# A change to a kernel

A Trainium2 kernel in Tile for eight cores. Each change is traced through the code before it is run; then its result is given, and at the end why.

## The kernel

This version passes the check below. Parts that the changes do not touch are left out, as marked.

~~~python
import contextlib
import numpy as np
import ml_dtypes
import concourse.bass as bass
from concourse import mybir
from concourse.dve_ops import TENSOR_TENSOR_REDUCE
from concourse.libnrt import CoreAddress, logical_to_physical_core_id
from concourse.replica_groups import get_dma_mask_from_physical
A = mybir.AluOpType
F = mybir.ActivationFunctionType
AX = mybir.AxisListType
f32 = mybir.dt.float32
f16 = mybir.dt.float16
bf16 = mybir.dt.bfloat16
GROUPS = [list(range(8))]
C8 = ("core_a", "core_b", "hbm")
def input_shard_spec():
    return {
        "x": (C8, None, None),
        "ctx_1024": (C8, None, None),
        "mask_Bx1x1xS2_ff0": (C8, None, None, None),
        "L1_ffn_gate_up_proj": (C8, None, None),
        "L1_ffn_down_proj": (C8, None, None),
    }
def _consts():
    p = np.arange(128)[:, None]
    c = np.arange(128)[None, :]
    ident = (p == c).astype(np.float32)
    kmask = 0.25 * (p // 16 == np.arange(8)[None, :])
    m2 = ((p >= 64) == (np.arange(32)[None, :] >= 16)).astype(np.float32)
    ind = np.zeros((128, 8, 128), np.float32)
    for j in range(8):
        ind[:, j, :] = -1.0 * ((p < 96) & (p % 32 == 1 + 2 * j + (c >= 64)))
    ones = np.ones((128, 128), np.float32)
    tri = (p < c).astype(np.float32)
    return np.concatenate([ident, kmask, m2, ind.reshape(128, -1), ones, tri], 1).astype(ml_dtypes.bfloat16)
def kernel(tc, ins, outs):
    nc = tc.nc
    out = outs[0]
    cst = nc.inline_tensor(_consts(), name="cst_tab")
    iot = nc.inline_tensor(np.arange(1, 1025, dtype=np.float16)[None, :], name="iota_tab")
    NCST = cst.shape[1]
    with tc.tile_pool(name="wp", bufs=1) as wp, tc.tile_pool(name="sp", bufs=1) as sp, \
            tc.tile_pool(name="tp", bufs=2) as tp, contextlib.ExitStack() as front:
        ps = front.enter_context(tc.tile_pool(name="ps", bufs=2, space=bass.MemoryType.PSUM))
        order = {}
        def seq(i):
            e = i.ins.engine
            if e in order:
                tc.add_manual_dep(i.ins, order[e].ins.name, mybir.DependencyInfo(mybir.DependencyClass.NoSync, mybir.DependencyReason.DATA))
            order[e] = i
            return i
        class InOrder:
            def __init__(self, eng):
                self.eng = eng
            def __getattr__(self, name):
                f = getattr(self.eng, name)
                return lambda *a, **k: seq(f(*a, **k))
        V, S, T, G = InOrder(nc.vector), InOrder(nc.scalar), InOrder(nc.tensor), InOrder(nc.gpsimd)
        def psS(dt=f32, n=1024):
            return ps.tile([128, n], dt, name="psS", tag="S", bufs=2)
        def psA(dt=f32, n=512):
            return ps.tile([128, n], dt, name="psA", tag="a", bufs=3)
        def psW(dt=f32, n=512):
            return ps.tile([128, n], dt, name="psW", tag="w", bufs=1)
        S.preload_act_table_set("natural_log_exp_and_others")
        wz = sp.tile([128, 512], bf16, name="wz", tag="jk2")
        V.memset(wz[:], 0.0)
        wzp = psW()
        for _ in range(7):
            T.matmul(wzp[:], lhsT=wz[:, 0:128], rhs=wz[:], start=True, stop=True)
        xb = sp.tile([128, 4, 256], bf16, name="xb", tag="xh", bufs=3)
        xsrc = ins["x"].rearrange("b (p j) d -> p (b j) d", p=128)
        nc.sync.dma_start(out=xb[:, 0:2], in_=xsrc[:, 0:2])
        nc.sync.dma_start(out=xb[:, 2:4], in_=xsrc[:, 2:4])
        ck = sp.tile([128, 168], bf16, name="ck")
        nc.scalar.dma_start(out=ck[:], in_=cst[:, 0:168])
        cx = sp.tile([64, 256], bf16, name="cx")
        nc.sync.dma_start(out=cx[:], in_=ins["ctx_1024"].rearrange("b k d -> (b k) d"))
        wraw = [sp.tile([128, 4, 2, 256], bf16, name="wraw0", tag="wr0"), sp.tile([128, 6, 2, 256], bf16, name="wraw1", tag="wr1")]
        wtr = sp.tile([128, 4, 2, 256], bf16, name="wtr", tag="wtr")
        slots = {"L0_xattn_wk": (0, 0), "L0_xattn_wq": (0, 1), "L0_xattn_wv": (0, 2), "L0_xattn_wo": (0, 3), "L0_ffn_w_block": (1, 4),
                 "L1_xattn_Wk": (1, 0), "L1_xattn_Wq": (1, 1), "L1_xattn_Wv": (1, 2), "L1_xattn_Wo": (1, 3)}
        def load_w(name, eng):
            a, b = slots[name]
            t = wraw[a][:, b]
            eng.dma_start(out=t, in_=ins[name].rearrange("(a p) d -> p a d", p=128))
            return t
        def load_col(name, eng):
            t = wp.tile([128, 2], bf16, name="c_" + name)
            eng.dma_start(out=t[:], in_=ins[name].rearrange("(a p) -> p a", p=128))
            return t
        def load_row(name, eng):
            t = wp.tile([128, 256], bf16, name="r_" + name)
            eng.dma_start(out=t[:], in_=ins[name][:].unsqueeze(0).to_broadcast([128, 256]))
            return t
        def load_row1(name, eng):
            t = wp.tile([1, 256], bf16, name="r_" + name)
            eng.dma_start(out=t[:], in_=ins[name][:].unsqueeze(0))
            return t
        wk0 = load_w("L0_xattn_wk", nc.scalar)
        wq0 = load_w("L0_xattn_wq", nc.scalar)
        bk0 = load_col("L0_xattn_bk", nc.sync)
        bq0 = load_col("L0_xattn_bq", nc.sync)
        gur = sp.tile([128, 16, 256], bf16, name="gur", tag="pT", bufs=2)
        gsrc = ins["L1_ffn_gate_up_proj"].rearrange("e (a p) d -> p (e a) d", p=128)
        nc.sync.dma_start(out=gur[:, 0:8], in_=gsrc[:, 0:8])
        nc.sync.dma_start(out=gur[:, 8:16], in_=gsrc[:, 8:16])
        wv0 = load_w("L0_xattn_wv", nc.sync)
        wo0 = load_w("L0_xattn_wo", nc.sync)
        ck2 = sp.tile([128, NCST - 168], bf16, name="ck2")
        nc.sync.dma_start(out=ck2[:], in_=cst[:, 168:NCST])
        mk = sp.tile([128, 64], bf16, name="mk")
        nc.sync.dma_start(out=mk[:], in_=ins["mask_Bx1x1xS2_ff0"].rearrange("b o q k -> (b o q) k").to_broadcast([128, 64]))
        bv0 = load_row1("L0_xattn_bv", nc.sync)
        bo0 = load_row1("L0_xattn_bo", nc.sync)
        wr = load_row("L0_ffn_w_router", nc.sync)
        wk1 = load_w("L1_xattn_Wk", nc.sync)
        bk1 = load_row1("L1_xattn_bk", nc.sync)
        wb = load_w("L0_ffn_w_block", nc.sync)
        wq1 = load_w("L1_xattn_Wq", nc.sync)
        bq1 = load_col("L1_xattn_bq", nc.sync)
        gw = sp.tile([8, 256], bf16, name="gw")
        nc.sync.dma_start(out=gw[:], in_=ins["L1_ffn_gate_w"][:, :])
        wo1 = load_w("L1_xattn_Wo", nc.sync)
        bo1 = load_row("L1_xattn_bo", nc.sync)
        wv1 = load_w("L1_xattn_Wv", nc.sync)
        bv1 = load_row1("L1_xattn_bv", nc.sync)
        x1 = sp.tile([128, 4, 256], f32, name="x1", tag="xf", bufs=5)
        dnr = sp.tile([128, 2, 1024], bf16, name="dnr", tag="xf", bufs=5)
        nc.sync.dma_start(out=dnr[:], in_=ins["L1_ffn_down_proj"].rearrange("e (a p) d -> p (e a) d", p=128))
        iota = sp.tile([128, 1024], f16, name="iota")
        nc.sync.dma_start(out=iota[:], in_=iot[:, :].to_broadcast([128, 1024]))
        identb = ck[:, 0:128]
        kmask = ck[:, 128:136]
        m2 = ck[:, 136:168]
        ind = ck2[:, 0:1024].rearrange("p (j c) -> p j c", j=8)
        ones = ck2[:, 1024:1152]
        tri = ck2[:, 1152:1280]
        eps = sp.tile([128, 1], f32, name="eps")
        V.memset(eps[:], 1e-5)
        msb = []
        for L in range(2):
            msb.append([])
            for h in range(2):
                t = sp.tile([128, 2, 128], bf16, name="ms%d%d" % (L, h))
                G.memset(t[:], 0.0)
                if L:
                    G.memset(t[:, :, 0:65:32], 1.0)
                msb[-1].append(t)
        ident16 = sp.tile([128, 128], f16, name="ident16")
        ident32 = sp.tile([128, 128], f32, name="ident32")
        m2f = sp.tile([128, 2], f32, name="m2f")
        G.tensor_copy(ident16[:], identb)
        G.tensor_copy(m2f[:], m2[:, 0:32:16])
        def cols_f32(b, name):
            t = sp.tile([128, 2], f32, name=name)
            G.tensor_copy(t[:], b[:])
            return t
        def evac(eng, dst, src):
            if eng is S:
                S.copy(dst, src)
            else:
                eng.tensor_copy(dst, src)
        def transpose_w(w, o, eng, pt):
            for k in range(2):
                for a in range(2):
                    T.transpose(pt[:, k * 256 + a * 128:k * 256 + (a + 1) * 128], w[:, a, k * 128:(k + 1) * 128], identb)
            if eng is not None:
                evac(eng, o.rearrange("p a d -> p (a d)"), pt[:])
        def k_mm(wkT, pk):
            for hh in range(2):
                for k in range(2):
                    T.matmul(pk[:, hh * 64:hh * 64 + 64], lhsT=wkT[:, k, hh * 128:(hh + 1) * 128], rhs=cT[:, k, 0, :], start=(k == 0), stop=(k == 1))
        def spread(kbd, hh, kt, eng):
            eng.tensor_tensor(kbd[:, hh], kt.unsqueeze(1).to_broadcast([128, 8, 64]), kmask.unsqueeze(2).to_broadcast([128, 8, 64]), op=A.mult)
        def prep_v(wvT, bv, pv):
            for k in range(2):
                T.matmul(pv[:, 0:256], lhsT=cT[:, k].rearrange("p r c -> p (r c)"), rhs=wvT[:, k, :], start=(k == 0), stop=False)
            T.matmul(pv[:, 0:256], lhsT=ones[0:1, :], rhs=bv[:], start=False, stop=True)
            return pv
        def place_v(L, pv, eng):
            vbd = wp.tile([128, 8, 34], f16, name="vbd%d" % L)
            G.tensor_copy(vbd[:, :, 32:34], m2[:, 0:32:16].unsqueeze(1).to_broadcast([128, 8, 2]))
            for i in range(2):
                o, src = vbd[:, :, i * 16:(i + 1) * 16], pv[:, 0:256].rearrange("p (j c) -> p j c", j=8)[:, :, i * 16:(i + 1) * 16]
                if eng is S:
                    S.activation(o, src, F.Copy, scale=m2f[:, i:i + 1])
                else:
                    eng.tensor_scalar(o, src, m2f[:, i:i + 1], None, A.mult)
            return vbd
        def stats(x, h, mv, o=0):
            sts = []
            for j in (2 * h - o, 2 * h + 1 - o):
                sts.append(tp.tile([128, 6], f32, name="st", bufs=4))
                V.bn_stats(sts[-1][:], x[:, j, :])
            for i in range(2):
                V.bn_aggr(mv[:, 2 * h + i, :], sts[i][:])
        def psO():
            return psS(f32, 512)[:].rearrange("p (j d) -> p j d", j=2)
        def rstd(mv, rs, a, b):
            S.activation(rs[:, a:b], mv[:, a:b, 1], F.Ln, bias=eps[:])
            S.activation(rs[:, a:b], rs[:, a:b], F.Exp, scale=-0.5)
        def nbias(mv, rs, nb, a, b):
            V.scalar_tensor_tensor(nb[:, a:b], mv[:, a:b, 0], -1.0, rs[:, a:b], A.mult, A.mult)
        def ln_tiles(name):
            return (sp.tile([128, 4, 2], f32, name="mv" + name), sp.tile([128, 4], f32, name="rs" + name),
                    sp.tile([128, 4], f32, name="nb" + name))
        def apply(o, x, rs, nb, j, eng, o_=0):
            src = x[:, j - o_, :]
            if eng is S:
                S.activation(o[:, j, :], src, F.Identity, bias=nb[:, j:j + 1], scale=rs[:, j:j + 1])
            else:
                eng.tensor_scalar(o[:, j, :], src, rs[:, j:j + 1], nb[:, j:j + 1], A.mult, A.add)
        def to_T(xn, o, h, eng):
            pt = psA(f16, 512)
            for k in range(2):
                for i in range(2):
                    T.transpose(pt[:, k * 256 + i * 128:k * 256 + (i + 1) * 128], xn[:, 2 * h + i, k * 128:(k + 1) * 128], ident16[:])
            evac(eng, o[:, :, h * 256:(h + 1) * 256], pt[:].rearrange("p (k c) -> p k c", k=2))
        def q_half(wqT, xT, qT, bqf, h, eng=V):
            pq = (psW() if h else psA(), psA())
            for hh in range(2):
                for k in range(2):
                    T.matmul(pq[hh][:, 0:256], lhsT=wqT[:, k, hh * 128:(hh + 1) * 128], rhs=xT[:, k, h * 256:(h + 1) * 256], start=(k == 0), stop=(k == 1))
            S.activation(qT[:, 0, h * 256:(h + 1) * 256], pq[0][:, 0:256], F.Identity, bias=bqf[:, 0:1])
            if eng is S:
                S.activation(qT[:, 1, h * 256:(h + 1) * 256], pq[1][:, 0:256], F.Identity, bias=bqf[:, 1:2])
            else:
                V.tensor_scalar(qT[:, 1, h * 256:(h + 1) * 256], pq[1][:, 0:256], bqf[:, 1:2], None, A.add)
        def mask_mm(mrow):
            sc = psS()
            for hh in range(2):
                T.matmul(sc[:, hh * 512:(hh + 1) * 512], lhsT=ones, rhs=mrow, start=True, stop=False)
            return sc
        def score_mm(sc, qT, kbd, j, start):
            for hh in range(2):
                T.matmul(sc[:, hh * 512:(hh + 1) * 512], lhsT=qT[:, hh, j * 128:(j + 1) * 128], rhs=kbd[:, hh].rearrange("p h k -> p (h k)"), start=start, stop=True)
        def scores(qT, kbd, mrow, j):
            sc = psS() if mrow is None else mask_mm(mrow)
            score_mm(sc, qT, kbd, j, mrow is None)
            return sc
        def rowmax(o, sc):
            V.tensor_reduce(o, sc[:].rearrange("p (h k) -> p h k", h=16), axis=AX.X, op=A.max)
        def warm(n):
            pt = psW()
            for _ in range(n):
                T.matmul(pt[:], lhsT=ones, rhs=ck2[:, 0:512], start=True, stop=True)
        def max_T(ms, mT, h, eng):
            pm = psA(bf16, 512)
            for i in range(2):
                T.transpose(pm[:, i * 128:(i + 1) * 128], ms[:, i, :], identb)
            evac(eng, mT[:, h * 256:(h + 1) * 256], pm[:, 0:256])
        def exps(kbd, qT, indL, mT, pT, h, hh):
            sT = psS()
            for i in range(4):
                o = sT[:, i * 256:(i + 1) * 256]
                T.matmul(o, lhsT=kbd[:, hh, 2 * i:2 * i + 2, :].rearrange("p h k -> p (h k)"), rhs=qT[:, hh, h * 256:(h + 1) * 256], start=True, stop=False)
                T.matmul(o, lhsT=indL[:, hh * 4 + i, :], rhs=mT[:, h * 256:(h + 1) * 256], start=False, stop=True)
            S.activation(pT[:, hh * 4:hh * 4 + 4, :].rearrange("p a c -> p (a c)"), sT[:], F.Exp)
        def pv_mm(pT, vbd, i):
            pc = psA()
            for jp in range(8):
                T.matmul(pc[:, jp * 34:(jp + 1) * 34], lhsT=pT[:, jp, i * 128:(i + 1) * 128], rhs=vbd[:, jp, :], start=True, stop=True)
            return pc[:, 0:272].rearrange("p (j c) -> p j c", j=8)
        def normalise(pcs, cn, h):
            rds = []
            for i in range(2):
                rds.append(tp.tile([128, 8, 2], f32, name="rdn"))
                V.reciprocal(rds[i][:], pcs[i][:, :, 32:34])
            for i in range(2):
                V.tensor_tensor(cn[:, 2 * h + i, :].rearrange("p (j s c) -> p j s c", j=8, s=2), pcs[i][:, :, 0:32].rearrange("p j (s c) -> p j s c", s=2), rds[i][:].unsqueeze(3).to_broadcast([128, 8, 2, 16]), op=A.mult)
        def o_mm(cT_, woT, po, h):
            for i in range(2):
                for hh in range(2):
                    T.matmul(po[:, i, :], lhsT=cT_[:, hh, (2 * h + i) * 128:(2 * h + i + 1) * 128], rhs=woT[:, hh, :], start=False, stop=(i + hh == 2))
        mine = sp.tile([128, 4096], bf16, name="mine", tag="pT", bufs=2)
        mind = sp.tile([128, 2048], bf16, name="mind", tag="xf", bufs=5)
        every = sp.tile([128, 8, 4096], bf16, name="every", tag="every", bufs=1)
        everd = sp.tile([128, 8, 2048], bf16, name="everd")
        def expert_T(n, pt, eng):
            if n < 4:
                for k in range(2):
# ... lines 284 to 298 left out
        cc = moe.enter_context(tc.collective(replica_groups=GROUPS, shared_outs=[every[:], everd[:]], sems=3))
        def send(n, dst, src):
            inc = cc.remote_dma_broadcast_einops(dst, src, remote_sem=cc.sems[n], repeat="R p f -> S p R f")
            seq(cc.triggers[-1])
            return inc
        xn0 = sp.tile([128, 4, 256], f16, name="xn0", tag="xh", bufs=3)
        xT0 = sp.tile([128, 2, 512], f16, name="xT0", tag="xT", bufs=2)
# ... lines 306 to 310 left out
        pt = psA(bf16, 512)
        for k in range(2):
            T.transpose(pt[:, k * 128:k * 128 + 64], cx[:, k * 128:(k + 1) * 128], identb[0:64, 0:64])
        cT = sp.tile([128, 2, 2, 64], bf16, name="cT")
# ... lines 315 to 326 left out
        kbd0 = wp.tile([128, 2, 8, 64], f16, name="kbd0")
        kts = [sp.tile([128, 64], f32, name="kt%d" % i) for i in range(2)]
# ... lines 329 to 335 left out
        qT0 = sp.tile([128, 2, 512], f16, name="qT0", tag="qT", bufs=1)
# ... lines 337 to 342 left out
        mf = sp.tile([128, 64], f32, name="mf")
        mh = sp.tile([128, 3, 64], bf16, name="mh")
        mr = sp.tile([128, 64], bf16, name="mr")
        ind1 = sp.tile([128, 8, 128], bf16, name="ind1")
# ... lines 347 to 359 left out
        mT0 = sp.tile([128, 512], bf16, name="mT0", tag="mT")
# ... lines 361 to 368 left out
        pT0 = [sp.tile([128, 8, 256], f16, name="pT0%d" % h, tag="pTh", bufs=2) for h in range(2)]
# ... lines 370 to 373 left out
        gst = sp.tile([8, 6], f32, name="gst")
        gmv = sp.tile([8, 2], f32, name="gmv")
        V.bn_stats(gst[:], gw[:])
        wst = sp.tile([128, 6], f32, name="wst")
        wmv = sp.tile([128, 2], f32, name="wmv")
# ... lines 379 to 381 left out
        gwc = sp.tile([8, 256], f32, name="gwc")
        wrc = sp.tile([128, 256], f32, name="wrc")
# ... lines 384 to 388 left out
        gwT = sp.tile([128, 2, 16], f16, name="gwT")
        wgT = sp.tile([128, 2, 16], f16, name="wgT")
        gtmp = sp.tile([128, 2, 16], f32, name="gtmp")
        gt2 = sp.tile([128, 2, 16], f32, name="gt2")
        wo1T = wraw[1][:, 5]
        def gate_prep1():
            pg = psW()
            for k in range(2):
                T.transpose(pg[:, k * 8:k * 8 + 8], gwc[:, k * 128:(k + 1) * 128], ident32[0:8, 0:8])
            S.copy(gtmp[:, :, 0:8], pg[:, 0:16].rearrange("p (k c) -> p k c", k=2))
            G.tensor_copy(gwT[:, :, 0:8], gtmp[:, :, 0:8])
            G.tensor_tensor(gwT[:, :, 8:16], gtmp[:, :, 0:8], gwT[:, :, 0:8], op=A.subtract)
        def gate_prep2(eng):
            pg = psW()
            for f in range(2):
                for k in range(2):
                    T.matmul(pg[:, f * 16:(f + 1) * 16], lhsT=wo1T[:, k, f * 128:(f + 1) * 128], rhs=gwT[:, k, :], start=(k == 0), stop=(k == 1))
            evac(eng, gt2[:], pg[:, 0:32].rearrange("p (k c) -> p k c", k=2))
            G.tensor_tensor(gt2[:, :, 0:8], gt2[:, :, 0:8], gt2[:, :, 8:16], op=A.add)
            G.tensor_copy(wgT[:, :, 0:8], gt2[:, :, 0:8])
            G.tensor_tensor(wgT[:, :, 8:16], gt2[:, :, 0:8], wgT[:, :, 0:8], op=A.subtract)
        cn0 = sp.tile([128, 4, 256], f16, name="cn0", tag="xh", bufs=3)
        cTx0 = sp.tile([128, 2, 512], f16, name="cTx0", tag="cTx", bufs=1)
        def residual0(po, h):
            T.matmul(po[:], lhsT=ones[0:1, :], rhs=bo0[:].unsqueeze(1).to_broadcast([1, 2, 256]), start=True, stop=False)
            for i in range(2):
                T.matmul(po[:, i, :], lhsT=identb, rhs=xb[:, 2 * h + i, :], start=False, stop=False)
        def router(j):
            jk = tp.tile([128, 256], bf16, name="jk", bufs=2)
            V.scalar_tensor_tensor(jk[:], x1[:, j, :], 1.0, wrc[:], A.mult, A.mult, accum_out=raw[:, j:j + 1])
        raw = sp.tile([128, 4], f32, name="raw")
        scr = sp.tile([128, 4], f32, name="scr")
        mv1, rs1, nb1 = ln_tiles("f")
        kbd1 = wp.tile([128, 2, 8, 64], f16, name="kbd1")
# ... lines 423 to 437 left out
        kt1 = sp.tile([128, 2, 64], f32, name="kt1")
# ... lines 439 to 451 left out
        xn1h = sp.tile([128, 4, 256], f16, name="xn1h", tag="xh", bufs=3)
        xT1 = sp.tile([128, 2, 512], f16, name="xT1", tag="xT", bufs=2)
        v1 = sp.tile([128, 4, 256], f32, name="v1", tag="xf", bufs=5)
        ges = [sp.tile([128, 2, 256], f32, name="ge%d" % h, tag="ge%d" % h) for h in range(2)]
# ... lines 456 to 463 left out
        def spread_scores(h):
            for j in (2 * h, 2 * h + 1):
                T.transpose(pb[:, j * 128:(j + 1) * 128], scr[:, j:j + 1].to_broadcast([128, 128]), ident32[:])
        def block(h):
            ph = psS(f32, 512)
            for i in range(2):
                j = h * 2 + i
                for k in range(2):
                    T.matmul(ph[:, i * 256:(i + 1) * 256], lhsT=xT1[:, k, j * 128:(j + 1) * 128], rhs=wb[:, k, :], start=(k == 0), stop=(k == 1))
            return ph
        def v1_add(j):
            G.tensor_tensor(v1[:, j, :], x1[:, j, :], xn1h[:, j, :], op=A.add)
        def ge_sub(j):
            G.tensor_tensor(ges[j // 2][:, j % 2, :], ges[j // 2][:, j % 2, :], xn1h[:, j, :], op=A.subtract)
# ... lines 478 to 504 left out
        rank = sp.tile([128, 4], f32, name="rank")
        sel = sp.tile([128, 4], f32, name="sel")
        def ranks(h, between=lambda: None):
            for j in (2 * h, 2 * h + 1):
                if j % 2:
                    between()
                jk2 = sp.tile([128, 512], bf16, name="jk2%d" % j, tag="jk2" if j % 2 else "jk3")
                V.tensor_scalar(jk2[:], pb[:], scr[:, j:j + 1], 0.0, A.is_gt, A.add, accum_out=rank[:, j:j + 1])
            V.tensor_scalar(sel[:, 2 * h:2 * h + 2], rank[:, 2 * h:2 * h + 2], 383.5, None, A.is_lt)
        ranks(0)
        warm(2)
        x2 = sp.tile([128, 4, 256], f32, name="x2", tag="xf", bufs=5)
        mv2, rs2, nb2 = ln_tiles("a1")
        def merge(j):
            V.scalar_tensor_tensor(x2[:, j, :], ges[j // 2][:, j % 2, :], sel[:, j:j + 1], v1[:, j, :], A.mult, A.add)
# ... lines 520 to 522 left out
        xr1 = sp.tile([128, 4, 256], f32, name="xr1", tag="xf", bufs=5)
        x3 = sp.tile([128, 4, 256], f32, name="x3", tag="xf", bufs=5)
        xn2 = sp.tile([128, 4, 256], f16, name="xn2", tag="xh", bufs=3)
        xT2 = sp.tile([128, 2, 512], f16, name="xT2", tag="xT", bufs=2)
        hl = sp.tile([128, 2, 4, 256], f16, name="hl", tag="pT", bufs=2)
        mrow = mr[:].unsqueeze(1).to_broadcast([128, 8, 64])
        def split_residual(j):
            G.tensor_tensor(xr1[:, j, :], x2[:, j, :], bo1[:], op=A.add)
            G.tensor_copy(hl[:, 0, j, :], xr1[:, j, :])
            G.tensor_tensor(hl[:, 1, j, :], xr1[:, j, :], hl[:, 0, j, :], op=A.subtract)
# ... lines 533 to 545 left out
        qT1 = sp.tile([128, 2, 512], f16, name="qT1", tag="qT", bufs=1)
# ... lines 547 to 560 left out
        mx = [sp.tile([128, 2, 16], f32, name="mx%d" % h) for h in range(2)]
        r1 = [sp.tile([128, 2, 16], f32, name="r1%d" % h) for h in range(2)]
        def split_max(h):
            ms = msb[1][h]
            G.tensor_copy(ms[:, :, 1:17], mx[h][:])
            G.tensor_tensor(r1[h][:], mx[h][:], ms[:, :, 1:17], op=A.subtract)
            G.tensor_copy(ms[:, :, 33:49], r1[h][:])
            G.tensor_tensor(ms[:, :, 65:81], r1[h][:], ms[:, :, 33:49], op=A.subtract)
        for j in range(4):
            split_residual(j)
# ... lines 571 to 573 left out
        xhl = [sp.tile([128, 2, 2, 256], f16, name="xhl%d" % h, tag="ge%d" % h) for h in range(2)]
        def residual_T(h, part, eng, pt):
            for k in range(2):
                for i in range(2):
                    T.transpose(pt[:, k * 256 + i * 128:k * 256 + (i + 1) * 128], hl[:, part, 2 * h + i, k * 128:(k + 1) * 128], ident16[:])
            evac(eng, xhl[h][:, part].rearrange("p k c -> p (k c)"), pt[:])
        mT1 = sp.tile([128, 512], bf16, name="mT1", tag="mT")
        sc.append(scores(qT1, kbd1, mrow, 2))
        rowmax(mx[1][:, 0, :], sc[2])
        residual_T(0, 0, S, psW(f16, 512))
        sc.append(scores(qT1, kbd1, mrow, 3))
        inc2 = send(2, everd[:], mind[:])
        max_T(msb[1][0], mT1, 0, S)
# ... lines 587 to 589 left out
        pT1 = [sp.tile([128, 8, 256], f16, name="pT1%d" % h, tag="pTh", bufs=2) for h in range(2)]
# ... lines 591 to 600 left out
        def residual1(h):
            po.append(psO())
            for part in range(2):
                T.matmul(po[h][:], lhsT=ident16[:], rhs=hl[:, part, 2 * h:2 * h + 2, :], start=(part == 0), stop=False)
        residual1(0)
        cn1 = sp.tile([128, 4, 256], f16, name="cn1", tag="xh", bufs=3)
        cTx1 = sp.tile([128, 2, 512], f16, name="cTx1", tag="cTx", bufs=1)
        lg = sp.tile([128, 4, 8], f32, name="lg")
        top = sp.tile([128, 4, 8], f32, name="top")
        def gate(h):
            pl = psW()
            for i in range(2):
                j = 2 * h + i
                mm = [(xhl[h][:, part, k, i * 128:(i + 1) * 128], gwT[:, k, :]) for part in range(2) for k in range(2)]
                mm += [(cTx1[:, hh, j * 128:(j + 1) * 128], wgT[:, hh, :]) for hh in range(2)]
                for n, (l, r) in enumerate(mm):
                    T.matmul(pl[:, i * 16:(i + 1) * 16], lhsT=l, rhs=r, start=(n == 0), stop=(n == len(mm) - 1))
            V.tensor_reduce(lg[:, 2 * h:2 * h + 2, :], pl[:, 0:32].rearrange("p (a s e) -> p a e s", a=2, s=2), axis=AX.X, op=A.add)
            for j in (2 * h, 2 * h + 1):
                V.max(top[:, j, :], lg[:, j, :])
        normalise(pcs, cn1, 0)
        pcs = [pv_mm(pT1[1], vbd1, 0), pv_mm(pT1[1], vbd1, 1)]
# ... lines 623 to 627 left out
        o_mm(cTx1, wo1, po[0], 0)
        S.copy(x3[:, 0:2, :], po[0][:])
        mv3, rs3, nb3 = ln_tiles("g")
        gate(1)
        sl = sp.tile([128, 4, 8], f32, name="sl")
        slb = sp.tile([128, 4, 8], bf16, name="slb")
        e1 = sp.tile([128, 4, 8], f32, name="e1")
        V.tensor_tensor(slb[:], lg[:], top[:, :, 1:2].to_broadcast([128, 4, 8]), op=A.is_ge)
        stats(x3, 0, mv3)
        pr = psA()
        o_mm(cTx1, wo1, po[1], 1)
        for j in range(4):
            T.matmul(pr[:, 32:40], lhsT=ones, rhs=slb[:, j, :], start=(j == 0), stop=(j == 3))
        T.matmul(pr[:, 0:32], lhsT=tri, rhs=slb[:].rearrange("p j e -> p (j e)"), start=True, stop=False)
        for j in range(3):
            T.matmul(pr[:, 8 * (j + 1):32], lhsT=ones, rhs=slb[:, j:j + 1, :].to_broadcast([128, 3 - j, 8]), start=False, stop=(j == 2))
        warm(11)
        S.copy(x3[:, 2:4, :], po[1][:])
        rstd(mv3, rs3, 0, 2)
        V.tensor_tensor(sl[:], lg[:], top[:, :, 1:2].to_broadcast([128, 4, 8]), op=A.is_ge)
        ni = sp.tile([1, 8], mybir.dt.int32, name="ni")
        V.tensor_scalar(ni[:], pr[0:1, 32:40], 1.0, None, A.max)
        rl = sp.tile([128, 4, 8], f32, name="rl")
        V.scalar_tensor_tensor(rl[:], pr[:, 0:32].rearrange("p (j e) -> p j e", j=4), 1.0, sl[:], A.add, A.mult)
        nbias(mv3, rs3, nb3, 0, 2)
        xn3h = sp.tile([128, 4, 256], bf16, name="xn3h", tag="xh", bufs=3)
        apply(xn3h, x3, rs3, nb3, 0, S)
        apply(xn3h, x3, rs3, nb3, 1, S)
        stats(x3, 1, mv3)
        rstd(mv3, rs3, 2, 4)
        ET = mybir.EngineType
        def counts(engines):
            _, cnt = nc.values_load_multi_w_load_instructions(ni[0:1, 0:8], engines=engines, min_val=1, max_val=512, skip_runtime_bounds_check_because='counts are clamped when they are written')
            return cnt
        def shapes(eng_, cnt):
            lst = []
            for q in range(2):
                rr = [eng_.shape_register(q * 4 + i) for i in range(4)]
                eng_.move_shape(rr, [[(1, cnt[q * 4 + i])] for i in range(4)])
                lst += rr
            return lst
        sV = shapes(nc.vector, counts([ET.DVE]))
        P = [sp.tile([128, 4, 512], bf16, name="P%d" % i, tag="pTh", bufs=2) for i in range(2)]
        def onehot(e, tiles=range(4)):
            for j in tiles:
                seq(nc.vector.tensor_scalar(P[e % 2][:, j, :].shape_from_register(sV[e]), iota[:, 0:512].shape_from_register(sV[e]), rl[:, j, e:e + 1], None, A.is_equal))
        onehot(0, (0, 1))
        nbias(mv3, rs3, nb3, 2, 4)
        onehot(0, (2, 3))
        apply(xn3h, x3, rs3, nb3, 2, S)
        apply(xn3h, x3, rs3, nb3, 3, V)
        S.preload_act_table_set("silu_and_others")
        cn8 = sp.tile([128, 8], f32, name="cn8")
        V.tensor_copy(cn8[:], pr[:, 32:40])
        dd = sp.tile([128, 4], f32, name="dd")
        cnt = counts([ET.PE, ET.Activation])
        sT, s1 = shapes(nc.tensor, cnt), shapes(nc.scalar, cnt)
        w1 = sp.tile([128, 4], f32, name="w1")
        V, S, T, G = nc.vector, nc.scalar, nc.tensor, nc.gpsimd
        cc.wait_inc(cc.sems[0], inc0, acquire=[every[:, :, 0:2048]])
        cc.wait_inc(cc.sems[1], inc1, acquire=[every[:, :, 2048:4096]])
        cc.wait_inc(cc.sems[2], inc2, acquire=[everd[:]])
        moe.close()
        front.close()
        ps2 = front.enter_context(tc.tile_pool(name="ps2", bufs=2, space=bass.MemoryType.PSUM))
        pg0 = ps2.tile([128, 2, 512], f32, name="psG", tag="gu", bufs=3)
        def psY(dt=f32, n=512):
            return ps2.tile([128, n], dt, name="psY", tag="y", bufs=2)
        xg = [sp.tile([128, 2, 512], bf16, name="xg%d" % i, tag=t, bufs=1) for i, t in enumerate(("qT", "cTx"))]
        sgt = [sp.tile([128, 2, 512], bf16, name="sg%d" % i, tag="xT", bufs=2) for i in range(2)]
        actt = [sp.tile([128, 8, 512], bf16, name="act%d" % i, tag="pT", bufs=2) for i in range(2)]
        yl2 = sp.tile([128, 2, 2, 512], bf16, name="yl", tag="wtr")
        yl = [yl2[:, i] for i in range(2)]
        yT = sp.tile([128, 2, 1536], bf16, name="yT", tag="wr1")
        seq(G.memset(yl2[:], 0.0))
        def gather(e, eng):
            for k in range(2):
                px = psY()
                for j in range(4):
                    seq(T.matmul(px[:].shape_from_register(sT[e]), lhsT=xn3h[:, j, k * 128:(k + 1) * 128], rhs=P[e % 2][:, j, :].shape_from_register(sT[e]), start=(j == 0), stop=(j == 3)))
                o = xg[e % 2][:, k, :]
                if eng is S:
                    seq(S.activation(o.shape_from_register(s1[e]), px[:].shape_from_register(s1[e]), F.Copy))
                else:
                    seq(V.tensor_copy(o.shape_from_register(sV[e]), px[:].shape_from_register(sV[e])))
        def gate_up(e, it):
            sg = sgt[it // 2 % 2][:, it % 2, :]
            pg = ps2.tile([128, 2, 512], f32, name="psG", tag="gu", bufs=3) if e + it else pg0
            for half in range(2):
                for k in range(2):
                    c0 = (half * 2 + it // 4) * 1024 + k * 512 + it % 4 * 128
                    seq(T.matmul(pg[:, half, :].shape_from_register(sT[e]), lhsT=every[:, e, c0:c0 + 128], rhs=xg[e % 2][:, k, :].shape_from_register(sT[e]), start=(k == 0), stop=(k == 1)))
            seq(S.activation(sg.shape_from_register(s1[e]), pg[:, 0, :].shape_from_register(s1[e]), F.Silu))
            seq(V.custom_op(TENSOR_TENSOR_REDUCE, out=actt[e % 2][:, it, :].shape_from_register(sV[e]), in0=pg[:, 1, :].shape_from_register(sV[e]), in1=sg.shape_from_register(sV[e]), s1=1.0))
        def down(e):
            for k in range(2):
                py = psY()
                for it in range(8):
                    seq(T.matmul(py[:].shape_from_register(sT[e]), lhsT=everd[:, e, it * 256 + k * 128:it * 256 + (k + 1) * 128], rhs=actt[e % 2][:, it, :].shape_from_register(sT[e]), start=(it == 0), stop=(it == 7)))
                seq(S.activation(yl[e % 2][:, k, :].shape_from_register(s1[e]), py[:].shape_from_register(s1[e]), F.Copy))
        def pack(e):
            seq(V.tensor_copy(yT[:, :, bass.ds(offs[e], 512)], yl[e % 2]))
        o2 = sp.tile([128, 3, 8], f32, name="o2")
        off = o2[:, 1, :]
        def offsets():
            oi = sp.tile([1, 8], mybir.dt.int32, name="oi")
            seq(V.memset(o2[:, 0, 0:1], 0.0))
            seq(V.tensor_copy(o2[:, 0, 1:8], cn8[:, 0:7]))
            for i, d in enumerate((1, 2, 4)):
                a_, b_ = o2[:, i % 2, :], o2[:, (i + 1) % 2, :]
                seq(V.tensor_copy(b_[:, 0:d], a_[:, 0:d]))
                seq(V.tensor_tensor(b_[:, d:8], a_[:, d:8], a_[:, 0:8 - d], op=A.add))
            seq(V.tensor_scalar(oi[:], off[0:1, :], 1024.0, None, A.min))
            return nc.values_load_multi_w_load_instructions(oi[0:1, 0:8], engines=[ET.DVE], min_val=0, max_val=1024, skip_runtime_bounds_check_because='counts are clamped when they are written')[1]
        gk = sp.tile([128, 4, 8], f32, name="gk")
        g1 = sp.tile([128, 4, 8], f32, name="g1")
        gs = sp.tile([128, 2, 4], f32, name="gs")
        w2 = sp.tile([128, 4], f32, name="w2")
        def choices():
            seq(V.tensor_tensor(dd[:], top[:, :, 1], top[:, :, 0], op=A.subtract))
            seq(V.tensor_tensor(dd[:], dd[:], rs3[:], op=A.mult))
            seq(V.tensor_tensor(gk[:], rl[:], off.unsqueeze(1).to_broadcast([128, 4, 8]), op=A.add))
            seq(V.tensor_tensor(e1[:], lg[:], top[:, :, 0:1].to_broadcast([128, 4, 8]), op=A.is_ge))
            seq(V.tensor_tensor(g1[:], gk[:], e1[:], op=A.mult))
            seq(V.tensor_reduce(gs[:, 0, :], g1[:], axis=AX.X, op=A.add))
            seq(V.tensor_tensor(sl[:], sl[:], e1[:], op=A.subtract))
            seq(V.tensor_tensor(g1[:], gk[:], sl[:], op=A.mult))
            seq(V.tensor_reduce(gs[:, 1, :], g1[:], axis=AX.X, op=A.add))
            seq(S.activation(w2[:], dd[:], F.Tanh, scale=0.5))
            seq(V.tensor_scalar(w1[:], w2[:], -0.5, 0.5, A.mult, A.add))
            seq(V.tensor_scalar(w2[:], w2[:], 0.5, 0.5, A.mult, A.add))
        Pw = [sp.tile([128, 4, 512], f16, name="Pw%d" % i, tag="xf", bufs=5) for i in range(2)]
        PT = [sp.tile([128, 4, 512], f16, name="PT%d" % i, tag="xf", bufs=5) for i in range(2)]
        q1 = sp.tile([128, 512], f16, name="q1", tag="jk2")
        q2 = sp.tile([128, 512], f16, name="q2", tag="jk3")
        def combine_weights(i, j, eng):
            q = q1 if eng is V else q2
            w = Pw[i][:, j, :]
            io = iota[:, i * 512:(i + 1) * 512]
            return (lambda: seq(eng.tensor_scalar(q[:], io, gs[:, 0, j:j + 1], w1[:, j:j + 1], A.is_equal, A.mult)),
                    lambda: seq(eng.tensor_scalar(w, io, gs[:, 1, j:j + 1], w2[:, j:j + 1], A.is_equal, A.mult)),
                    lambda: seq(eng.tensor_tensor(w, q[:], w, op=A.add)))
        def combine_T(i, c):
            pt = psY(f16, 512)
            for j in range(4):
                seq(T.transpose(pt[:, j * 128:(j + 1) * 128], Pw[i][:, j, c * 128:(c + 1) * 128], ident16[:]))
            seq(S.copy(PT[i][:, c, :], pt[:]))
        fill = {}
        n = 0
        for i, j in ((0, 0), (0, 1), (0, 2), (1, 0), (1, 1)):
            for f in combine_weights(i, j, V):
                fill.setdefault((1 + n // 4, 1 + 2 * (n % 4)), []).append(f)
                n += 1
        for n in range(8):
            fill.setdefault((5 + n // 3, 1 + 2 * (n % 3)), []).append(lambda i=n // 4, c=n % 4: combine_T(i, c))
        Y = sp.tile([128, 8, 256], bf16, name="Y", tag="wr0")
        def unpack(c, eng):
            pt = psY(bf16, 512)
            for i in range(2):
                for k in range(2):
                    seq(T.transpose(pt[:, i * 256 + k * 128:i * 256 + (k + 1) * 128], yT[:, k, (c + i) * 128:(c + i + 1) * 128], identb))
            o = Y[:, c:c + 2, :]
            src = pt[:].rearrange("p (a d) -> p a d", a=2)
            seq(S.copy(o, src) if eng is S else V.tensor_copy(o, src))
        for n in range(2):
            fill.setdefault((7, 4 + 2 * n), []).append(lambda c=2 * n: unpack(c, V))
        gather(0, V)
        onehot(1)
        for e in range(8):
            for it in range(8):
                gate_up(e, it)
                if e and it == 1:
                    down(e - 1)
                if it == 3:
                    if e:
                        pack(e - 1)
                    else:
                        offs = offsets()
                if it == 4 and e < 7:
                    gather(e + 1, S)
                for f in fill.get((e, it), ()):
                    f()
            if e == 0:
                choices()
                for i, j in ((0, 3), (1, 2), (1, 3)):
                    for f in combine_weights(i, j, G):
                        f()
            if e < 6:
                onehot(e + 2)
        pos = [ps2.tile([128, 2, 512], f32, name="psG", tag="gu", bufs=3)[:, 0, 0:256] for _ in range(3)]
        ob = sp.tile([128, 1024], bf16, name="ob", tag="xh", bufs=3)
        def combine(j, half):
            for c in range(4 * half, 4 * half + 4):
                seq(T.matmul(pos[j], lhsT=PT[half][:, c % 4, j * 128:(j + 1) * 128], rhs=Y[:, c, :], start=(c == 0), stop=(c == 7)))
        combine(0, 0)
        combine(1, 0)
        down(7)
        pack(7)
        combine(2, 0)
        unpack(4, V)
        unpack(6, S)
        pos.append(psY()[:, 0:256])
        combine(3, 0)
        for j in range(4):
            combine(j, 1)
            seq(V.tensor_tensor(ob[:, j * 256:(j + 1) * 256], pos[j], x3[:, j, :], op=A.add))
        fin = sp.tile([128, 8, 4, 256], bf16, name="fin", tag="every", bufs=1)
        def peer(arm, r):
            node = arm.logical - arm.logical % 8
            return CoreAddress.from_physical(logical_to_physical_core_id(node + r, arm.node_id_4)), logical_to_physical_core_id(node + r, arm.node_id_4)
        ov = out.rearrange("b (p j) d -> p b j d", p=128)
        with tc.collective(replica_groups=GROUPS, shared_outs=[fin[:]], sems=7) as cc:
            for arm in tc.SwitchCoreId([mybir.EngineType.Pool, mybir.EngineType.SP, mybir.EngineType.Activation]):
                me = arm.logical % 8
                if me:
                    to, phys = peer(arm, 0)
                    mask = get_dma_mask_from_physical(int(arm) % 128, phys)
                    for j in range(4):
                        cc.remote_dma(fin[:, me, j, :], ob[:, j * 256:(j + 1) * 256], remote_sem=cc.sems[me - 1], pid=to.pnc, routing_id=to.rid, dma_engine_mask=mask)
                else:
                    nc.scalar.dma_start(out=ov[:, 0], in_=ob[:].rearrange("p (j d) -> p j d", j=4))
                    cc.wait_entry_barrier(synchronizes=[fin[:]])
# ... lines 850 to 852 left out
                    for r in range(1, 8):
                        eng = (nc.gpsimd, nc.sync, nc.scalar)[r % 3]
                        eng.dma_start(out=ov[:, r], in_=fin[:, r])
~~~

## The check

Each version is built for the chip and then run in the instruction-level simulator with its race detector on. The run must end, and the outputs must be finite and agree with the reference within bounds. A version can fail by a data race, a semaphore race, a deadlock, NaN or inf, wrong values, a read of memory that it has not written, or a refusal by the build. The simulator fills memory that was never written with NaN and refuses most reads of bytes that still belong to an earlier tile. Tile gives a tile its slot at its first write; tiles of one tag take their slots in the order in which the code first writes them, while other ready work may be reordered; a deadlock over slots is found when the kernel is built. The race detector takes semaphore waits and drains, with what follows from them, as order. Queue order serves between TensorE's matmuls and transposes, except in the row-tile case below; on another engine it does not order a compute instruction's write after an earlier compute instruction's read, whatever the distance. It also counts as data races, when nothing orders them, two engines on one PSUM bank and 32-partition quadrant, reads included; two matmuls from different row tiles of one tiling mode into one bank and quadrant; and two Pool instructions in which different Q7 cores both read or both write the same 16 partitions, the cores being counted from each operand's start partition. A wait on an engine's compute instruction covers its earlier compute instructions. Most reads of SBUF or PSUM bytes last written under another tensor's name are refused, padding included.

## Change 1, to the kernel above

~~~diff
--- before.py
+++ after.py
@@ -38,10 +38,10 @@
     nc = tc.nc
     out = outs[0]
     cst = nc.inline_tensor(_consts(), name="cst_tab")
-    iot = nc.inline_tensor(np.arange(1, 1025, dtype=np.float16)[None, :], name="iota_tab")
+    iot = nc.inline_tensor(np.arange(1, 513, dtype=np.float16)[None, :], name="iota_tab")
     NCST = cst.shape[1]
     with tc.tile_pool(name="wp", bufs=1) as wp, tc.tile_pool(name="sp", bufs=1) as sp, \
-            tc.tile_pool(name="tp", bufs=2) as tp, contextlib.ExitStack() as front:
+            tc.tile_pool(name="tp", bufs=2) as tp, tc.tile_pool(name="dp", bufs=1, space=bass.MemoryType.DRAM) as dp, contextlib.ExitStack() as front:
         ps = front.enter_context(tc.tile_pool(name="ps", bufs=2, space=bass.MemoryType.PSUM))
         order = {}
         def seq(i):
@@ -129,8 +129,8 @@
         x1 = sp.tile([128, 4, 256], f32, name="x1", tag="xf", bufs=5)
         dnr = sp.tile([128, 2, 1024], bf16, name="dnr", tag="xf", bufs=5)
         nc.sync.dma_start(out=dnr[:], in_=ins["L1_ffn_down_proj"].rearrange("e (a p) d -> p (e a) d", p=128))
-        iota = sp.tile([128, 1024], f16, name="iota")
-        nc.sync.dma_start(out=iota[:], in_=iot[:, :].to_broadcast([128, 1024]))
+        iota = sp.tile([128, 512], f16, name="iota")
+        nc.sync.dma_start(out=iota[:], in_=iot[:, :].to_broadcast([128, 512]))
         identb = ck[:, 0:128]
         kmask = ck[:, 128:136]
         m2 = ck[:, 136:168]
@@ -631,6 +631,10 @@
         gate(1)
         sl = sp.tile([128, 4, 8], f32, name="sl")
         slb = sp.tile([128, 4, 8], bf16, name="slb")
+        yl2 = sp.tile([128, 2, 2, 512], bf16, name="yl", tag="wtr")
+        G.memset(yl2[:], 0.0)
+        wt = sp.tile([128, 2, 4, 2], f32, name="wt")
+        G.iota(wt[:, :, :, 0], pattern=[[0, 2], [128, 4]], base=1, channel_multiplier=1, allow_small_or_imprecise_dtypes=True)
         e1 = sp.tile([128, 4, 8], f32, name="e1")
         V.tensor_tensor(slb[:], lg[:], top[:, :, 1:2].to_broadcast([128, 4, 8]), op=A.is_ge)
         stats(x3, 0, mv3)
@@ -649,6 +653,8 @@
         V.tensor_scalar(ni[:], pr[0:1, 32:40], 1.0, None, A.max)
         rl = sp.tile([128, 4, 8], f32, name="rl")
         V.scalar_tensor_tensor(rl[:], pr[:, 0:32].rearrange("p (j e) -> p j e", j=4), 1.0, sl[:], A.add, A.mult)
+        cn8 = sp.tile([128, 8], f32, name="cn8")
+        V.tensor_copy(cn8[:], pr[:, 32:40])
         nbias(mv3, rs3, nb3, 0, 2)
         xn3h = sp.tile([128, 4, 256], bf16, name="xn3h", tag="xh", bufs=3)
         apply(xn3h, x3, rs3, nb3, 0, S)
@@ -677,12 +683,57 @@
         apply(xn3h, x3, rs3, nb3, 2, S)
         apply(xn3h, x3, rs3, nb3, 3, V)
         S.preload_act_table_set("silu_and_others")
-        cn8 = sp.tile([128, 8], f32, name="cn8")
-        V.tensor_copy(cn8[:], pr[:, 32:40])
+        o2 = sp.tile([128, 3, 8], f32, name="o2")
+        off = o2[:, 1, :]
+        oi = sp.tile([1, 8], mybir.dt.int32, name="oi")
+        G.memset(o2[:, 0, 0:1], 0.0)
+        G.tensor_copy(o2[:, 0, 1:8], cn8[:, 0:7])
+        for i, d in enumerate((1, 2, 4)):
+            a_, b_ = o2[:, i % 2, :], o2[:, (i + 1) % 2, :]
+            G.tensor_copy(b_[:, 0:d], a_[:, 0:d])
+            G.tensor_tensor(b_[:, d:8], a_[:, d:8], a_[:, 0:8 - d], op=A.add)
+        G.tensor_scalar(oi[:], off[0:1, :], 1024.0, None, A.min)
+        offs = nc.values_load_multi_w_load_instructions(oi[0:1, 0:8], engines=[ET.DVE], min_val=0, max_val=1024, skip_runtime_bounds_check_because='counts are clamped when they are written')[1]
         dd = sp.tile([128, 4], f32, name="dd")
+        gk = sp.tile([128, 4, 8], f32, name="gk")
+        g1 = sp.tile([128, 2, 4, 8], f32, name="g1")
+        gs = sp.tile([128, 2, 4], f32, name="gs")
+        gi = [sp.tile([128, 2, 4], mybir.dt.int32, name="gi%d" % i) for i in range(2)]
+        w2 = sp.tile([128, 4], f32, name="w2")
+        G.tensor_tensor(dd[:], top[:, :, 1], top[:, :, 0], op=A.subtract)
+        G.tensor_tensor(dd[:], dd[:], rs3[:], op=A.mult)
+        S.activation(w2[:], dd[:], F.Tanh, scale=0.5)
+        G.tensor_tensor(e1[:], lg[:], top[:, :, 0:1].to_broadcast([128, 4, 8]), op=A.is_ge)
+        G.tensor_tensor(gk[:], rl[:], off.unsqueeze(1).to_broadcast([128, 4, 8]), op=A.add)
+        G.tensor_tensor(sl[:], sl[:], e1[:], op=A.subtract)
+        G.tensor_tensor(g1[:, 0], gk[:], e1[:], op=A.mult)
+        G.tensor_tensor(g1[:, 1], gk[:], sl[:], op=A.mult)
+        for n in (4, 2):
+            G.tensor_tensor(g1[:, :, :, 0:n], g1[:, :, :, 0:n], g1[:, :, :, n:2 * n], op=A.add)
+        G.tensor_tensor(gs[:], g1[:, :, :, 0], g1[:, :, :, 1], op=A.add)
+        G.tensor_scalar(wt[:, 0, :, 1], w2[:], -0.5, 0.5, A.mult, A.add)
+        G.tensor_scalar(wt[:, 1, :, 1], w2[:], 0.5, 0.5, A.mult, A.add)
+        G.tensor_scalar(gs[:], gs[:], -1.0, 1023.0, A.add, A.min)
+        idx = sp.tile([128, 8], mybir.dt.uint32, name="idx")
+        G.tensor_copy(gi[0][:], gs[:])
+        V.tensor_scalar(gi[1][:], gi[0][:], 7, None, A.logical_shift_right)
+        V.tensor_scalar(gi[0][:], gi[0][:], 127, 3, A.bitwise_and, A.logical_shift_left)
+        V.tensor_tensor(idx[:], gi[0][:].rearrange("p a j -> p (a j)"), gi[1][:].rearrange("p a j -> p (a j)"), op=A.bitwise_or)
+        tab = dp.tile([1024, 2], f32, name="tab")
+        puts = []
+        for n in range(8):
+            puts.append(G.indirect_dma_start(out=tab[:, :], out_offset=bass.IndirectOffsetOnAxis(ap=idx[:, n:n + 1], axis=0), in_=wt[:, n // 4, n % 4, :], in_offset=None))
+            for p_ in puts[:-1]:
+                tc.declare_no_dep(puts[-1].ins, p_.ins)
+        tw = sp.tile([128, 8, 2], f32, name="tw")
+        got = nc.sync.dma_start(out=tw[:], in_=tab[:].rearrange("(p c) t -> p c t", p=128))
+        for p_ in puts:
+            tc.add_manual_dep(got.ins, p_.ins.name, mybir.DependencyInfo(mybir.DependencyClass.Sync, mybir.DependencyReason.DATA))
+        PT = [sp.tile([128, 4, 512], f16, name="PT%d" % i, tag="xf", bufs=5) for i in range(2)]
+        for c in range(8):
+            G.tensor_scalar(PT[c // 4][:, c % 4, :], iota[:], tw[:, c, 0:1], tw[:, c, 1:2], A.is_equal, A.mult)
         cnt = counts([ET.PE, ET.Activation])
         sT, s1 = shapes(nc.tensor, cnt), shapes(nc.scalar, cnt)
-        w1 = sp.tile([128, 4], f32, name="w1")
         V, S, T, G = nc.vector, nc.scalar, nc.tensor, nc.gpsimd
         cc.wait_inc(cc.sems[0], inc0, acquire=[every[:, :, 0:2048]])
         cc.wait_inc(cc.sems[1], inc1, acquire=[every[:, :, 2048:4096]])
@@ -696,10 +747,8 @@
         xg = [sp.tile([128, 2, 512], bf16, name="xg%d" % i, tag=t, bufs=1) for i, t in enumerate(("qT", "cTx"))]
         sgt = [sp.tile([128, 2, 512], bf16, name="sg%d" % i, tag="xT", bufs=2) for i in range(2)]
         actt = [sp.tile([128, 8, 512], bf16, name="act%d" % i, tag="pT", bufs=2) for i in range(2)]
-        yl2 = sp.tile([128, 2, 2, 512], bf16, name="yl", tag="wtr")
         yl = [yl2[:, i] for i in range(2)]
         yT = sp.tile([128, 2, 1536], bf16, name="yT", tag="wr1")
-        seq(G.memset(yl2[:], 0.0))
         def gather(e, eng):
             for k in range(2):
                 px = psY()
@@ -727,59 +776,7 @@
                 seq(S.activation(yl[e % 2][:, k, :].shape_from_register(s1[e]), py[:].shape_from_register(s1[e]), F.Copy))
         def pack(e):
             seq(V.tensor_copy(yT[:, :, bass.ds(offs[e], 512)], yl[e % 2]))
-        o2 = sp.tile([128, 3, 8], f32, name="o2")
-        off = o2[:, 1, :]
-        def offsets():
-            oi = sp.tile([1, 8], mybir.dt.int32, name="oi")
-            seq(V.memset(o2[:, 0, 0:1], 0.0))
-            seq(V.tensor_copy(o2[:, 0, 1:8], cn8[:, 0:7]))
-            for i, d in enumerate((1, 2, 4)):
-                a_, b_ = o2[:, i % 2, :], o2[:, (i + 1) % 2, :]
-                seq(V.tensor_copy(b_[:, 0:d], a_[:, 0:d]))
-                seq(V.tensor_tensor(b_[:, d:8], a_[:, d:8], a_[:, 0:8 - d], op=A.add))
-            seq(V.tensor_scalar(oi[:], off[0:1, :], 1024.0, None, A.min))
-            return nc.values_load_multi_w_load_instructions(oi[0:1, 0:8], engines=[ET.DVE], min_val=0, max_val=1024, skip_runtime_bounds_check_because='counts are clamped when they are written')[1]
-        gk = sp.tile([128, 4, 8], f32, name="gk")
-        g1 = sp.tile([128, 4, 8], f32, name="g1")
-        gs = sp.tile([128, 2, 4], f32, name="gs")
-        w2 = sp.tile([128, 4], f32, name="w2")
-        def choices():
-            seq(V.tensor_tensor(dd[:], top[:, :, 1], top[:, :, 0], op=A.subtract))
-            seq(V.tensor_tensor(dd[:], dd[:], rs3[:], op=A.mult))
-            seq(V.tensor_tensor(gk[:], rl[:], off.unsqueeze(1).to_broadcast([128, 4, 8]), op=A.add))
-            seq(V.tensor_tensor(e1[:], lg[:], top[:, :, 0:1].to_broadcast([128, 4, 8]), op=A.is_ge))
-            seq(V.tensor_tensor(g1[:], gk[:], e1[:], op=A.mult))
-            seq(V.tensor_reduce(gs[:, 0, :], g1[:], axis=AX.X, op=A.add))
-            seq(V.tensor_tensor(sl[:], sl[:], e1[:], op=A.subtract))
-            seq(V.tensor_tensor(g1[:], gk[:], sl[:], op=A.mult))
-            seq(V.tensor_reduce(gs[:, 1, :], g1[:], axis=AX.X, op=A.add))
-            seq(S.activation(w2[:], dd[:], F.Tanh, scale=0.5))
-            seq(V.tensor_scalar(w1[:], w2[:], -0.5, 0.5, A.mult, A.add))
-            seq(V.tensor_scalar(w2[:], w2[:], 0.5, 0.5, A.mult, A.add))
-        Pw = [sp.tile([128, 4, 512], f16, name="Pw%d" % i, tag="xf", bufs=5) for i in range(2)]
-        PT = [sp.tile([128, 4, 512], f16, name="PT%d" % i, tag="xf", bufs=5) for i in range(2)]
-        q1 = sp.tile([128, 512], f16, name="q1", tag="jk2")
-        q2 = sp.tile([128, 512], f16, name="q2", tag="jk3")
-        def combine_weights(i, j, eng):
-            q = q1 if eng is V else q2
-            w = Pw[i][:, j, :]
-            io = iota[:, i * 512:(i + 1) * 512]
-            return (lambda: seq(eng.tensor_scalar(q[:], io, gs[:, 0, j:j + 1], w1[:, j:j + 1], A.is_equal, A.mult)),
-                    lambda: seq(eng.tensor_scalar(w, io, gs[:, 1, j:j + 1], w2[:, j:j + 1], A.is_equal, A.mult)),
-                    lambda: seq(eng.tensor_tensor(w, q[:], w, op=A.add)))
-        def combine_T(i, c):
-            pt = psY(f16, 512)
-            for j in range(4):
-                seq(T.transpose(pt[:, j * 128:(j + 1) * 128], Pw[i][:, j, c * 128:(c + 1) * 128], ident16[:]))
-            seq(S.copy(PT[i][:, c, :], pt[:]))
         fill = {}
-        n = 0
-        for i, j in ((0, 0), (0, 1), (0, 2), (1, 0), (1, 1)):
-            for f in combine_weights(i, j, V):
-                fill.setdefault((1 + n // 4, 1 + 2 * (n % 4)), []).append(f)
-                n += 1
-        for n in range(8):
-            fill.setdefault((5 + n // 3, 1 + 2 * (n % 3)), []).append(lambda i=n // 4, c=n % 4: combine_T(i, c))
         Y = sp.tile([128, 8, 256], bf16, name="Y", tag="wr0")
         def unpack(c, eng):
             pt = psY(bf16, 512)
@@ -798,22 +795,14 @@
                 gate_up(e, it)
                 if e and it == 1:
                     down(e - 1)
-                if it == 3:
-                    if e:
-                        pack(e - 1)
-                    else:
-                        offs = offsets()
+                if it == 3 and e:
+                    pack(e - 1)
                 if it == 4 and e < 7:
                     gather(e + 1, S)
+                if it % 2 and e < 6:
+                    onehot(e + 2, (it // 2,))
                 for f in fill.get((e, it), ()):
                     f()
-            if e == 0:
-                choices()
-                for i, j in ((0, 3), (1, 2), (1, 3)):
-                    for f in combine_weights(i, j, G):
-                        f()
-            if e < 6:
-                onehot(e + 2)
         pos = [ps2.tile([128, 2, 512], f32, name="psG", tag="gu", bufs=3)[:, 0, 0:256] for _ in range(3)]
         ob = sp.tile([128, 1024], bf16, name="ob", tag="xh", bufs=3)
         def combine(j, half):
~~~

### Trace

1. Hunks in order.
   - `iot`/`iota` shrink from 1024 to 512 columns, and a DRAM pool `dp` is opened.
   - `yl2` (tag `wtr`) and its memset move up, and a new `wt` has its column 0 filled by `G.iota`.
   - `cn8` is copied out of `pr` earlier.
   - Offsets, choices and weights now run on Pool before the collective waits. They give `idx`, eight indirect writes into `tab`, one read into `tw`, and `PT` (tag `xf`) built directly. `w1` goes.
   - The old `yl2` allocation, `offsets`, `choices`, `Pw`, `q1`, `q2`, `combine_weights` and `combine_T` are removed.
   - `onehot(e + 2)` is spread over odd `it`.

2. Does anything still read iota columns 512 and above? `onehot` reads `iota[:, 0:512]`, and the removed `combine_weights` was the only reader of the upper half. The new reader takes `iota[:]`, 512 wide, for a 512-wide `PT[..][:, c % 4, :]`. The shapes agree.

3. `yl2` has 2·2·512·2 = 4096 bytes, as `wtr` has (4·2·256·2). Could `wtr` be read after the new memset? Between the new and old places, the printed lines read `wo1`, loaded into `wraw[1][:, 3]`, and no slice of `wtr`. A reader would have to lie before `gate(1)`, and the slot release covers it. The later writer is `down`, on ScalarE, and `pack` reads under the same name. No gap appears.

4. `wt[:, :, :, 0]` takes pattern [[0,2],[128,4]], base 1, multiplier 1. For partition 0, j=0 the value is 1; for partition 5, j=2 it is 262; for partition 127, j=3 it is 512. Both choices receive it. Column 1 is written by the two `G.tensor_scalar` calls on `wt[:, 0, :, 1]` and `wt[:, 1, :, 1]`. All 16 words per partition are written before the DMAs read them.

5. Offsets. With `o2[:,0]` = 0, c0..c6:
   - i=0, d=1 goes row 0 to row 1;
   - i=1, d=2 goes row 1 to row 0;
   - i=2, d=4 goes row 0 to row 1.

   Row 1 is `off`, the exclusive prefix. Each step writes the row that it does not read. `cn8` is SBUF, so Pool touches no PSUM. All full-height operands start at partition 0, so each Q7 core stays on its own 16 partitions; `oi` uses `off[0:1, :]`, also partition 0. The DVE register load of `oi` is a tracked cross-engine read of a Pool write.

6. Is `sl` changed before `rl` needs it? `rl` is formed earlier from `sl`; the subtraction `sl - e1` comes later on Pool, a tracked write after read. `gk` is `rl + off`, then masked by `e1` and by `sl`. The fold with n=4 adds 0:4 and 4:8, n=2 adds 0:2 and 2:4, and the last add gives `gs` from columns 0 and 1. The in-place operands coincide exactly with the output, so each element reads itself. Exactly one nonzero per token and choice survives in absence of ties.

7. Is the permutation right? For position g = 300 (zero based), `gi[1]` = 300 >> 7 = 2 and (300 & 127) << 3 = 44·8 = 352; `or` gives 354. The shift leaves the low three bits clear and g >> 7 is at most 7, so `or` adds. `tab[:].rearrange("(p c) t -> p c t", p=128)` puts row 354 at p=44, c=2, and 2·128+44 = 300. For g=0 the row is 0; for g=1023 it is 127·8+7 = 1023. `gi[1]` is written before `gi[0]` is overwritten. The immediates go to bit operations, whose raw-bit mode the Trainium skill (DVE scalar operands and raw-bit mode) describes as exact. Input int32 and output uint32 are both 4 bytes; whether the builder objects to the differing names is not settled by a printed line.

8. Are all 1024 rows written, and once? Ranks from `tri`, the `ones` terms and the added 1 run 1..count within each expert. The exclusive prefix separates the experts. Two choices for 512 tokens give a total of 1024, so g covers 0..1023 with no repeats. `cn8` copies the unclamped counts, as it must. A tie at the second logit would break this, but fp32 logits make it unlikely. Thus `tw` reads no unwritten word.

9. Do the eight puts race? `declare_no_dep` removes their mutual order. Their rows are disjoint by step 8, and the Trainium skill's DMA page demands unique indices only within one DMA, and waits where one DMA reads what another wrote. `got` is that reader: it has a `Sync` manual dependency on every member of `puts`, so eight completions precede it. A detector taking the whole of `tab` as each write's footprint would complain; that is a residual risk. `idx` and `wt` are not rewritten afterwards. `G` wraps the call, and `seq` returns an object with `.ins`, as the list uses.

10. Is `PT` aligned with `combine`? `PT[c // 4][p, c % 4, t]` is the weight where token t+1 equals `tw[p, c, 0]`. The old `combine_T` put position c·128+p on partitions and token j·128+q on columns. `combine` reads `lhsT=PT[half][:, c % 4, j*128:(j+1)*128]`; `Y[:, c]` holds position c·128+p. Weights: choice 0 receives 0.5−0.5·tanh, choice 1 receives 0.5+0.5·tanh, the same expressions as before.

11. Tag `xf`, five slots of 4096 bytes. By the printed names the users are `x1`, `dnr`, `mind`, `v1`, `x2`, `xr1`, `x3`, then `PT0`, `PT1`. At the first `PT` write `x3` is live, and `mind` may be held by the send. The final readers of `x1`, `v1`, `x2` and `xr1` lie before the residual matmuls, and `dnr` serves `expert_T` (partly left out), which ends before `send(2)`. At least three slots can be free, so two `PT` tiles fit even before `moe.close()`.

12. Is there a cycle? Pool makes `dd`; ScalarE makes `w2` after it; Pool makes `wt`, `gs`, `gi[0]`; DVE makes `idx`; Pool issues the puts; SP loads `tw`; Pool makes `PT`. DVE's earlier queue entries (`cn8`, `onehot`, `apply`) need ScalarE, PE, the `iota` load and its own register loads. Each edge points forward in program order. Tanh ran after the `silu_and_others` preload before, and does again.

13. Spread `onehot`. At e=0, it=1 writes `P[0][:, 0]` for expert 2; `gather(0)`, its last reader, was traced earlier. At e=3, it=3 writes `P[1][:, 1]` for expert 5, read by `gather(3)` at (2, 4) already; `gather(4)` at (3, 4) reads `P[0]`. At e=5, it=7 writes tile 3 for expert 7, before `gather(7)` at (6, 4). Tiles 0, 1, 2, 3 are all covered.

14. Removed names: `w1`, `Pw`, `q1`, `q2`, `combine_T` have no remaining use. `offs` exists before the first `pack(0)`, at (1, 3). SBUF growth is a few hundred bytes against 1024 bytes freed from `iota`.

15. Weighing: no printed line yields a certain fault. The riskiest access is the read of `tab` after eight mutually unordered scatters. It is closed by the per-put `Sync` `add_manual_dep` loop together with the unique indices of step 8. Lesser doubts are the detector's footprint for indirect writes and the int32 to uint32 `bitwise_or`. The forecast is a pass.

Verdict before the run: it passes the check (chance of passing: 77 in 100).

### Result

The version was refused by the build.

~~~text
AssertionError: tensor_tensor on nc.gpsimd: is_ge with in0 dt.float32, in1 dt.float32 and out dt.float32 has no Pool-engine datapath: with a floating-point out the Pool engine runs only pow, or add, subtract and mult on floating-point inputs (neuron-cc: NCC_IBIR766 "the Pool engine only supports pow/add/subtract/mult for float TensorTensor", or NCC_IXCG966 / NCC_IXCG083 when in0 is a 32- or 64-bit integer); use nc.vector.tensor_tensor
~~~

## Trying a fix

The message refuses a `tensor_tensor` on `nc.gpsimd` with op `is_ge`, both inputs and the output float32. With a floating-point output, Pool runs only pow, or add, subtract and mult on floating-point inputs. The change sets this off by moving the old `choices` body to `G`: `e1`, `lg` and `top` are f32 tiles, and `G.tensor_tensor(e1[:], lg[:], top[:, :, 0:1]..., op=A.is_ge)` is the printed Pool call that matches. The other float `tensor_tensor` calls that the change puts on Pool use add, subtract or mult. The repair must produce the same mask on an engine that has the comparison. VectorE ran this very line before, and `slb` and `sl` still do so, hence only this call moves back.

~~~diff
--- before.py
+++ after.py
@@ -704,5 +704,5 @@
         G.tensor_tensor(dd[:], dd[:], rs3[:], op=A.mult)
         S.activation(w2[:], dd[:], F.Tanh, scale=0.5)
-        G.tensor_tensor(e1[:], lg[:], top[:, :, 0:1].to_broadcast([128, 4, 8]), op=A.is_ge)
+        V.tensor_tensor(e1[:], lg[:], top[:, :, 0:1].to_broadcast([128, 4, 8]), op=A.is_ge)
         G.tensor_tensor(gk[:], rl[:], off.unsqueeze(1).to_broadcast([128, 4, 8]), op=A.add)
         G.tensor_tensor(sl[:], sl[:], e1[:], op=A.subtract)
~~~

The mask is again formed by the comparison that passed on VectorE, from `lg` and `top`, which VectorE wrote. Pool then waits for `e1`; VectorE waits for Pool only at the later `gi` work and the offset loads, so no cycle arises, and no space is added. Hidden risks remain: Pool's `min` into int32 `oi`, `bitwise_or` from int32 into uint32 `idx`, and how the detector and the written-memory check treat the eight scatters into `tab`. Chance of passing: 62 in 100.

The patched version was refused by the build.

~~~text
AssertionError: tensor_tensor: the bit-vector op bitwise_or needs in0, in1 and out of the same dtype (or, for a shift of a 64-bit in0, a uint32 in1), got in0 dt.int32, in1 dt.int32 and out dt.uint32 (neuron-cc: its ISA check s3s3d3_tt_src_dst_dtype fails with "inst failed assertion check")
~~~

### A second try, on top of the first

The first fault is gone: the build gets past `is_ge` and refuses a line that it hid. The message names a `bitwise_or` with in0 and in1 int32 and out uint32, where a bit-vector op needs one dtype. Both `gi` tiles are int32 and `idx` is uint32, so it is the `V.tensor_tensor(idx[:], ...)` that the change adds; trace step 7 left its types open. The operands share no set bit, one being a multiple of 8 up to 1016 and the other at most 7, so an add gives the same rows up to 1023, exactly. A draft with that add alone met a TypeError: `declare_no_dep()` lacks the required keyword `reason`. The change's call in the `puts` loop passes only two instructions, so it has to state one: the rows are disjoint.

~~~diff
--- before.py
+++ after.py
@@ -719,5 +719,5 @@
         V.tensor_scalar(gi[1][:], gi[0][:], 7, None, A.logical_shift_right)
         V.tensor_scalar(gi[0][:], gi[0][:], 127, 3, A.bitwise_and, A.logical_shift_left)
-        V.tensor_tensor(idx[:], gi[0][:].rearrange("p a j -> p (a j)"), gi[1][:].rearrange("p a j -> p (a j)"), op=A.bitwise_or)
+        V.tensor_tensor(idx[:], gi[0][:].rearrange("p a j -> p (a j)"), gi[1][:].rearrange("p a j -> p (a j)"), op=A.add)
         tab = dp.tile([1024, 2], f32, name="tab")
         puts = []
@@ -725,5 +725,5 @@
             puts.append(G.indirect_dma_start(out=tab[:, :], out_offset=bass.IndirectOffsetOnAxis(ap=idx[:, n:n + 1], axis=0), in_=wt[:, n // 4, n % 4, :], in_offset=None))
             for p_ in puts[:-1]:
-                tc.declare_no_dep(puts[-1].ins, p_.ins)
+                tc.declare_no_dep(puts[-1].ins, p_.ins, reason="the scatters write disjoint rows of tab")
         tw = sp.tile([128, 8, 2], f32, name="tw")
         got = nc.sync.dma_start(out=tw[:], in_=tab[:].rearrange("(p c) t -> p c t", p=128))
~~~

The add is free of the bit-vector rule and stays far below 2^24, and the keyword is the one that the TypeError names. No tile or space total changes. What may still lie behind these lines: the types of the two instruction arguments of `declare_no_dep`, the detector's footprint for eight mutually unordered scatters into `tab`, the written-bytes check on the read into `tw`, and the `xf` slots for `PT`. Several untested parts make this little better than even. Chance of passing: 55 in 100.

The patched version passed the check.

The run confirms that the three patched lines together pass the check; the patched version was not run on a chip. The patch cures the refusals. It gives up one Pool comparison, which returns to VectorE, and the bitwise form of the last index step; the unordered scatters stay. Giving `gi` and `idx` one dtype would be another place to mend. No printed run tests the `reason` hunk alone.

## Why change 1 failed

Two rules decide the case, both from the build's messages. By the first, a Pool `tensor_tensor` with a floating-point output has no comparison. Before the change, `choices()` issued this one as `seq(V.tensor_tensor(e1[:], ... op=A.is_ge))`, on an engine that has it. The Pool comparisons with `A.is_equal` are `tensor_scalar` calls, a form the passing kernel also used through `combine_weights(i, j, G)`.

By the second, a bit-vector `tensor_tensor` takes both inputs and the output in one dtype, save that a shift of a 64-bit in0 may take a uint32 in1; equal width is not enough. The kernel before the change had no printed bitwise operation, so nothing there had met this rule. An arithmetic add is not bound by it.

The second try reports a third fault behind these two: `declare_no_dep` requires the keyword `reason`, which the change's call left out. The output of a run with only the first two faults mended is not printed.

On a chip. The build refuses this version, so no program exists and nothing reaches a chip.

The trace in hindsight. Step 6 followed `gk`, `e1`, `sl` and the fold, and named `e1` as a mask, but never quoted the `G.tensor_tensor(... op=A.is_ge)` that writes it. Step 5 checked Pool operands only for PSUM and start partition. Neither tested whether an operation legal on VectorE is legal on Pool. The printed code gave the place to test: the deleted line was `V.tensor_tensor` with `A.is_ge`, and the Pool `tensor_tensor` calls printed in the earlier kernel use add or subtract.

Step 15's claim that no printed line yields a certain fault is therefore false. Step 7 noticed that int32 inputs meet a uint32 output, and the run after the first try turned that doubt into the second refusal; step 15 had ranked it as a lesser one. Step 7's remark that `or` adds is what makes the repair exact. Step 9 relied on `declare_no_dep` without checking its arguments, and the patched version adds a `reason=` to that call. The detector-footprint doubt of steps 9 and 15 did not materialise: the patched version keeps the eight puts and their `Sync` edges. The recounted numbers of steps 3, 5, 7 and 13 hold.

To carry over. When elementwise work moves from VectorE to Pool, check the opcode of each moved `tensor_tensor` along with its dtypes: by this build's message, a float output allows only pow, or add, subtract and mult on float inputs, so a `tensor_tensor` comparison such as `is_ge` with a float output belongs on VectorE. Check too that a bit-vector `tensor_tensor` has one dtype throughout, apart from the exception for a shift of a 64-bit in0.
